# A change to a kernel

A Trainium2 kernel in Tile. Each change is traced through the code before it is run; then its result is given, and at the end why.

## The inputs

From the reference program:

~~~python
kernel_name = 'mk_perceiver_d1_seqx_r4_c046d2'
~~~

The reference program's inputs, by name, type and shape:

~~~text
x: float32 [128, 32, 512]
ctx_2048: float32 [128, 257, 512]
mask_BxSx4224_bf0: bool [128, 32, 1056]
L0_xattn_wq: float32 [512, 512]
L0_xattn_wk: float32 [512, 512]
L0_xattn_wv: float32 [512, 512]
L0_xattn_wo: float32 [512, 512]
L0_attn_attn_norm_w: float32 [512]
L0_attn_Wq: float32 [512, 512]
L0_attn_Wk: float32 [512, 512]
L0_attn_Wv: float32 [512, 512]
L0_attn_conv_q: float32 [512, 4]
L0_attn_conv_k: float32 [512, 4]
L0_attn_conv_v: float32 [512, 4]
L0_attn_Wbeta: float32 [32, 512]
L0_attn_out_norm_w: float32 [512]
L0_attn_Wout: float32 [512, 512]
L0_attn_mlp_norm_w: float32 [512]
L0_attn_Wgate: float32 [1408, 512]
L0_attn_Wup: float32 [1408, 512]
L0_attn_Wdown: float32 [512, 1408]
L0_ffn_w_gate: float32 [2048, 512]
L0_ffn_w_up: float32 [2048, 512]
L0_ffn_w_down: float32 [512, 2048]
~~~

## The kernel

This version passes the check below.

~~~python
import math
from contextlib import ExitStack
import concourse.bass as bass
import concourse.tile as tile
from concourse import mybir
from concourse.masks import make_identity
from concourse._compat import with_exitstack
FP = mybir.dt.float32
BF = mybir.dt.bfloat16
AF = mybir.ActivationFunctionType
ALU = mybir.AluOpType
AX = mybir.AxisListType
PSUM = bass.MemoryType.PSUM
DRAM = bass.MemoryType.DRAM
P = 128
D = 512
DC = D // P
NB = 128
T = 32
NT = NB * T
LC = 257
NK = LC + T
H = 32
HD = 16
TAPS = 4
FF = 1408
FC = FF // P
IF = 2048
IC = IF // P
LN_EPS = 1e-5
RMS_EPS = 1e-6
Q_EPS = 1e-5
MAGIC = 12582912.0
def bc(ap, n):
    return ap.unsqueeze(len(ap.shape)).to_broadcast([*ap.shape, n])
def pools(tc, *specs):
    stack = ExitStack()
    got = []
    for name, bufs, *space in specs:
        kw = {"space": space[0]} if space else {}
        got.append(stack.enter_context(tc.tile_pool(name=name, bufs=bufs, reuse_waits="tile", **kw)))
    return stack, got
class Ctx:
    def __init__(self, ctx, tc):
        self.tc, self.nc = tc, tc.nc
        nc = self.nc
        const = ctx.enter_context(tc.tile_pool(name="const", bufs=1))
        self.ident = const.tile([P, P], FP, name="ident")
        make_identity(nc, self.ident)
        self.identb = const.tile([P, P], BF, name="identb")
        nc.vector.tensor_copy(self.identb, self.ident)
        self.ones = const.tile([P, P], FP, name="ones")
        nc.vector.memset(self.ones, 1.0)
        self.ln_eps = const.tile([P, 1], FP, name="ln_eps")
        nc.vector.memset(self.ln_eps, LN_EPS)
        self.rms_eps = const.tile([P, 1], FP, name="rms_eps")
        nc.vector.memset(self.rms_eps, RMS_EPS)
    def mean_var(self, pool, x, mv):
        st = pool.tile([P, 6], FP, name="bn_st")
        self.nc.vector.bn_stats(st, x)
        self.nc.vector.bn_aggr(mv, st)
    def transposed(self, ps, x, ident, dtype=FP):
        rows, n = x.shape[0], x.shape[1] // P
        pt = ps.tile([P, n, rows], dtype, name="ps")
        for c in range(n):
            self.nc.tensor.transpose(pt[:, c, :], x[:, c * P : (c + 1) * P], ident[:rows, :rows])
        return pt
def load_rows(nc, dst, src):
    nc.sync.dma_start(dst, src.rearrange("(c p) n -> p c n", p=P))
def mixed(*steps):
    lists = [[0.0, total, s] for total, s in steps if s is not None]
    while lists:
        one = min(lists, key=lambda a: a[0] / a[1])
        cost = next(one[2], None)
        if cost is None:
            lists.remove(one)
        else:
            one[0] += cost
def part(steps, cost):
    done = 0.0
    while done < cost:
        c = next(steps, None)
        if c is None:
            return
        done += c
        yield c
def quantised_weights(g: Ctx, pool, st, ps, out, weights):
    nc = g.nc
    for (src, dst), sc in zip(weights, out):
        k, m = src.shape
        rows = src.rearrange("(c p) n -> p c n", p=P)
        pieces = [rows[:, c, n : n + D] for c in range(k // P) for n in range(0, m, D)]
        def load(piece):
            t = pool.tile([P, D], FP, name="raw", bufs=3)
            nc.sync.dma_start(t, piece)
            return t
        sums = st.tile([P, len(pieces)], FP, name="sums", bufs=1)
        for i, piece in enumerate(pieces):
            nc.vector.tensor_reduce(
                sums[:, i : i + 1], load(piece), AX.X, ALU.add, apply_absolute_value=True
            )
            yield
        tot = st.tile([P, 1], FP, name="tot", bufs=1)
        nc.vector.tensor_reduce(tot, sums, AX.X, ALU.add)
        pt = ps.tile([P, 1], FP, name="ps")
        nc.tensor.matmul(pt, g.ones, tot, start=True, stop=True)
        nc.vector.tensor_scalar(sc, pt, 1.0 / (k * m), Q_EPS, ALU.mult, ALU.max)
        inv = st.tile([P, 1], FP, name="inv", bufs=1)
        nc.vector.reciprocal(inv, sc)
        nc.vector.tensor_scalar_mul(sc, sc, 1.0 / 127.0)
        for i, piece in enumerate(pieces):
            t = load(piece)
            q = pool.tile([P, D], BF, name="qw")
            nc.vector.tensor_scalar(t, t, inv, 1.0, ALU.mult, ALU.min)
            nc.vector.tensor_scalar(t, t, -1.0, MAGIC, ALU.max, ALU.add)
            nc.vector.tensor_scalar(q, t, MAGIC, None, ALU.subtract)
            nc.gpsimd.dma_start(dst[:, i * D : (i + 1) * D], q)
            yield
def cross_attention(g: Ctx, x, ctx_kv, wqT, wkT, wvT, woT, x1, scales, ffn_weights):
    tc, nc = g.tc, g.nc
    SG = 512
    scale = 1.0 / math.sqrt(D)
    stack, (wp1, qp, wp2, sp, wp3, xp, cp, wk, st, ps) = pools(
        tc, ("a_w1", 1), ("a_q", 2), ("a_w2", 1), ("a_sg", 2), ("a_w3", 1), ("a_x", 8), ("a_ctx", 2),
        ("a_wk", 2), ("a_st", 4), ("a_ps", 8, PSUM),
    )
    with stack:
        def load_x(s):
            xt = []
            for i in range(SG // P):
                t = xp.tile([P, D], FP, name="xt")
                r = s * SG + i * P
                nc.sync.dma_start(t, x[r : r + P, :])
                xt.append(t)
            return xt
        def load_ctx(gi):
            b0 = gi * 4
            cx = cp.tile([P, 4, 2, D], FP, name="cx", bufs=3)
            nc.sync.dma_start(
                cx.rearrange("p b r d -> p b (r d)"),
                ctx_kv[b0 : b0 + 4, 0 : LC - 1, :].rearrange("b (p r) d -> p b (r d)", r=2),
            )
            cl = cp.tile([4, D], FP, name="cl")
            nc.sync.dma_start(cl, ctx_kv[b0 : b0 + 4, LC - 1, :])
            vx = cp.tile([T + 1, 4, D], FP, name="vx")
            nc.sync.dma_start(vx[T : T + 1], ctx_kv[b0 : b0 + 4, LC - 1, :].unsqueeze(0))
            return cx, cl, vx
        def keys(ctx_tiles, hT, kT, i):
            cx, cl, vx = ctx_tiles
            pv = ps.tile([P, D], FP, name="ps")
            for dc in range(DC):
                nc.tensor.matmul(
                    pv, hT[:, dc, i * P : (i + 1) * P], w["v"][:, dc, :],
                    start=dc == 0, stop=dc == DC - 1,
                )
            vn = wk.tile([P, D], FP, name="vn")
            nc.vector.tensor_copy(vn, pv)
            for j in range(4):
                nc.gpsimd.dma_start(vx[0:T, j, :], vn[j * T : (j + 1) * T, :])
            kall = cp.tile([P, DC, 4, NK], FP, name="kall", bufs=1)
            for j in range(4):
                for r in range(2):
                    pt = g.transposed(ps, cx[:, j, r, :], g.ident)
                    dst = kall[:, :, j, r * P : (r + 1) * P]
                    (nc.vector.tensor_copy if r else nc.scalar.copy)(dst, pt)
            pl = g.transposed(ps, cl, g.ident)
            nc.vector.tensor_copy(kall[:, :, :, NK - 1], pl)
            nc.gpsimd.tensor_copy(
                kall[:, :, :, 2 * P : 2 * P + T],
                kT[:, :, i * P : (i + 1) * P].rearrange("p c (b t) -> p c b t", b=4),
            )
            return kall
        def weights(kall, qT, i):
            sc = ps.tile([P, NK], FP, name="ps")
            for ec in range(DC):
                for j in range(4):
                    q0 = i * P + j * T
                    nc.tensor.matmul(
                        sc[j * T : (j + 1) * T, :], qT[:, ec, q0 : q0 + T], kall[:, ec, j, :],
                        start=ec == 0, stop=ec == DC - 1,
                    )
            nms = st.tile([P, 1], FP, name="nms")
            nc.vector.tensor_reduce(nms, sc, AX.X, ALU.max, negate=True)
            nc.vector.tensor_scalar_mul(nms, nms, scale)
            pr = wk.tile([P, NK], FP, name="pr")
            rs = st.tile([P, 1], FP, name="rs")
            nc.scalar.activation(pr, sc, AF.Exp, bias=nms, scale=scale, accum_out=rs)
            nc.vector.reciprocal(rs, rs)
            return pr, rs
        def turned(pr):
            pp = ps.tile([P, 3, P], FP, name="ps")
            for r in range(3):
                m = P if r < 2 else T + 1
                nc.tensor.transpose(pp[0:m, r, :], pr[:, r * P : r * P + m], g.ident)
            prT = wk.tile([P, 3, P], FP, name="prT")
            nc.scalar.copy(prT[:, 0:2, :], pp[:, 0:2, :])
            nc.vector.tensor_copy(prT[0 : T + 1, 2, :], pp[0 : T + 1, 2, :])
            return prT
        def values(cx, vx, prT, rinv):
            av = ps.tile([P, D], FP, name="ps")
            for r in range(3):
                for j in range(4):
                    js = slice(j * T, (j + 1) * T)
                    if r < 2:
                        lhsT, rhs = prT[:, r, js], cx[:, j, r, :]
                    else:
                        lhsT, rhs = prT[0 : T + 1, 2, js], vx[:, j, :]
                    nc.tensor.matmul(av[js, :], lhsT, rhs, start=r == 0, stop=r == 2)
            ao = wk.tile([P, D], FP, name="ao")
            nc.vector.tensor_scalar_mul(ao, av, rinv)
            return ao
        def flipped(ao):
            aoT = wk.tile([P, DC, P], FP, name="aoT")
            nc.scalar.copy(aoT, g.transposed(ps, ao, g.ident))
            return aoT
        def project(n, xt, aoT):
            po = ps.tile([P, D], FP, name="ps")
            for dc in range(DC):
                nc.tensor.matmul(
                    po, aoT[:, dc, :], w["o"][:, dc, :], start=dc == 0, stop=dc == DC - 1
                )
            xo = wk.tile([P, D], FP, name="xo")
            nc.vector.tensor_add(xo, po, xt)
            nc.gpsimd.dma_start(x1[n * P : (n + 1) * P, :], xo)
        xt = load_x(0)
        loaded, quantised = {0: load_ctx(0), 1: load_ctx(1)}, None
        soft, out = None, None
        w = {}
        for n, src, wp in (("q", wqT, wp1), ("k", wkT, wp1), ("v", wvT, wp2), ("o", woT, wp3)):
            w[n] = wp.tile([P, DC, D], FP, name=f"w{n}")
            load_rows(nc, w[n], src)
        for s in range(NT // SG):
            mv = st.tile([P, SG // P, 2], FP, name="mv")
            for i in range(SG // P):
                g.mean_var(st, xt[i], mv[:, i, :])
            rstd = st.tile([P, SG // P], FP, name="rstd")
            nc.scalar.activation(rstd, mv[:, :, 1], AF.Sqrt, bias=g.ln_eps)
            nc.vector.reciprocal(rstd, rstd)
            hT = sp.tile([P, DC, SG], FP, name="hT")
            for i in range(SG // P):
                xn = wk.tile([P, D], FP, name="xn")
                nc.vector.tensor_scalar(
                    xn, xt[i], mv[:, i, 0:1], rstd[:, i : i + 1], ALU.subtract, ALU.mult
                )
                nc.scalar.copy(hT[:, :, i * P : (i + 1) * P], g.transposed(ps, xn, g.ident))
            qT = sp.tile([P, DC, SG], FP, name="qT", bufs=1)
            kT = sp.tile([P, DC, SG], FP, name="kT", bufs=1)
            for wn, dst in ((w["q"], qT), (w["k"], kT)):
                for ec in range(DC):
                    pp = ps.tile([P, SG], FP, name="ps")
                    for dc in range(DC):
                        nc.tensor.matmul(
                            pp, wn[:, dc, ec * P : (ec + 1) * P], hT[:, dc, :],
                            start=dc == 0, stop=dc == DC - 1,
                        )
                    (nc.vector.tensor_copy if ec % 2 else nc.scalar.copy)(dst[:, ec, :], pp)
            if quantised is None:
                quantised = quantised_weights(g, qp, st, ps, scales, ffn_weights)
            xt_next = load_x(s + 1) if s + 1 < NT // SG else None
            for i in range(SG // P):
                n = s * (SG // P) + i
                kept = loaded.pop(n)
                kall = keys(kept, hT, kT, i)
                if soft is not None:
                    m, xm, (cx, _, vx), pr, rs = soft
                    prT = turned(pr)
                if out is not None:
                    project(*out)
                    out = None
                if soft is not None:
                    ao = values(cx, vx, prT, rs)
                if n + 2 < NT // P:
                    loaded[n + 2] = load_ctx(n + 2)
                for _ in range(2):
                    next(quantised, None)
                got = weights(kall, qT, i)
                if soft is not None:
                    out = m, xm, flipped(ao)
                for _ in range(2):
                    next(quantised, None)
                soft = n, xt[i], kept, *got
            xt = xt_next
        project(*out)
        m, xm, (cx, _, vx), pr, rs = soft
        project(m, xm, flipped(values(cx, vx, turned(pr), rs)))
SG = 512
NG = NT // SG
GT = SG // P
GB = SG // T
H4 = 4
NC8 = H // H4
HH = 8
TB = 256
NTL = TB // P
SOLVE = 82.0
def scaled_rows(nc, wp, name, norm, ws, engine=None):
    mul = engine.mul if engine else nc.vector.tensor_scalar_mul
    nw = wp.tile([P, DC], FP, name=name, bufs=1)
    nc.sync.dma_start(nw, norm.rearrange("(c p) -> p c", p=P))
    for t in ws:
        for dc in range(DC):
            mul(t[:, dc, :], t[:, dc, :], nw[:, dc : dc + 1])
class Substitution:
    def __init__(self, g, pool, ld, vd, ud):
        self.nc, self.pool, self.ld, self.vd, self.ud = g.nc, pool, ld, vd, ud
    def solve(self, gi):
        nc = self.nc
        L = self.pool.tile([P, T, H4, T + 1], FP, name="L")
        nc.sync.dma_start(
            L.rearrange("p s h t -> p (s h t)"),
            self.ld[gi].rearrange("c (b s) f -> (c b) (s f)", s=T),
        )
        W = self.pool.tile([P, T, H4, HD], FP, name="W", bufs=2)
        nc.sync.dma_start(
            W.rearrange("p t h v -> p (t h v)"),
            self.vd[gi].rearrange("c (b t) f -> (c b) (t f)", t=T),
        )
        for s in range(T):
            nc.vector.tensor_mul(W[:, s], W[:, s], bc(L[:, s, :, T], HD))
            n = T - 1 - s
            if n:
                pr = self.pool.tile([P, T - 1, H4, HD], FP, name="pr")
                nc.vector.tensor_mul(
                    pr[:, 0:n],
                    bc(L[:, s, :, s + 1 : T].rearrange("p h t -> p t h"), HD),
                    W[:, s].unsqueeze(1).to_broadcast([P, n, H4, HD]),
                )
                yield 0.3 + 0.07 * n
                nc.vector.tensor_sub(W[:, s + 1 :], W[:, s + 1 :], pr[:, 0:n])
            yield 0.1 + 0.07 * n
        nc.gpsimd.dma_start(
            self.ud[gi].rearrange("c (b t) f -> (c b) (t f)", t=T),
            W.rearrange("p t h v -> p (t h v)"),
        )
def delta_products(
    g: Ctx, x1, stats, norm_w, wqT, wkT, wvT, conv_q, conv_k, conv_v, wbT, heads, headsT, causal,
    ld, vd, pd, beside,
):
    tc, nc = g.tc, g.nc
    KT = 256
    stack, (xp, wp1, wk1, wp, st, wk, wp2, wk2, wp3, wk3, psp, psn, ps, psg) = pools(
        tc, ("b_x", 4), ("b_w1", 1), ("b_h", 2), ("b_w", 1), ("b_st", 4), ("b_k", 2), ("b_w2", 1),
        ("b_v", 1), ("b_m", 2), ("b_g", 3), ("b_pp", 3, PSUM), ("b_pn", 1, PSUM), ("b_ps", 2, PSUM),
        ("b_pg", 2, PSUM),
    )
    with stack:
        w, cw = {}, {}
        for n, src, p in (("k", wkT, wp1), ("q", wqT, wp1), ("v", wvT, wp2)):
            w[n] = p.tile([P, DC, D], FP, name=f"w{n}")
            load_rows(nc, w[n], src)
        w["b"] = wp.tile([P, DC, H], FP, name="wb")
        load_rows(nc, w["b"], wbT)
        for n, src in (("q", conv_q), ("k", conv_k), ("v", conv_v)):
            cw[n] = wp.tile([P, DC, TAPS], FP, name=f"cw{n}")
            nc.sync.dma_start(cw[n], src.rearrange("(c p) j -> p c j", p=P))
        hs = wp.tile([P, DC, H], FP, name="hs")
        nc.sync.dma_start(hs, heads.rearrange("(c p) h -> p c h", p=P))
        hsT = wp.tile([2 * H, DC, P], FP, name="hsT")
        for n in range(2):
            nc.sync.dma_start(hsT[n * H : (n + 1) * H], headsT.rearrange("h (c p) -> h c p", p=P))
        cm = wp.tile([P, T], FP, name="cm")
        nc.sync.dma_start(cm, causal)
        scaled_rows(nc, wp, "nw", norm_w, [w["k"], w["q"], w["v"], w["b"]])
        eps2 = wp.tile([P, 1], FP, name="eps2")
        nc.vector.memset(eps2, LN_EPS * RMS_EPS)
        tiny = wp.tile([P, 1], FP, name="tiny")
        nc.vector.memset(tiny, 1e-30)
        kqm = [wp3.tile([P, HH, 2, KT], FP, name=f"kqm{i}", bufs=1) for i in range(3)]
        for t in kqm:
            nc.gpsimd.memset(t, 0.0)
        turn = {"kqm": 0}
        def take(name, of):
            turn[name] += 1
            return of[turn[name] % len(of)]
        def load(gi):
            mv, _ = stats[gi]
            xt = []
            for i in range(GT):
                xt.append(xp.tile([P, D], FP, name="xt"))
                r0 = gi * SG + i * P
                nc.sync.dma_start(xt[i], x1[r0 : r0 + P, :])
                g.mean_var(st, xt[i], mv[:, i, :])
            return xt
        def factors(gi):
            mv, rs = stats[gi]
            nc.scalar.activation(rs[:, :, 0], mv[:, :, 1], AF.Sqrt, bias=g.ln_eps)
            nc.scalar.activation(
                rs[:, :, 1], mv[:, :, 1], AF.Sqrt, bias=eps2, scale=1.0 + RMS_EPS
            )
            nc.vector.reciprocal(rs, rs)
        def channels(hT, n, ec, dst):
            pp = psp.tile([P, GB, T], FP, name="pp")
            for dc in range(DC):
                nc.tensor.matmul(
                    pp.rearrange("p b t -> p (b t)"), w[n][:, dc, ec * P : (ec + 1) * P],
                    hT[:, dc, :], start=dc == 0, stop=dc == DC - 1,
                )
            acc = wk.tile([P, GB, T], FP, name="acc", bufs=3)
            nc.scalar.activation(acc, pp, AF.Copy, scale=cw[n][:, ec, TAPS - 1 : TAPS])
            for d in range(1, TAPS):
                nc.vector.scalar_tensor_tensor(
                    acc[:, :, d:], pp[:, :, : T - d], cw[n][:, ec, TAPS - 1 - d : TAPS - d],
                    acc[:, :, d:], ALU.mult, ALU.add,
                )
            nc.scalar.activation(acc, acc, AF.Silu)
            nc.scalar.activation(dst, acc.rearrange("p b t -> p (b t)"), AF.Silu)
        def lengths(kq, pn, ec):
            sq = wk.tile([P, 2, SG], FP, name="sq")
            nc.scalar.activation(sq, kq[:, ec], AF.Square)
            for n in range(2):
                nc.tensor.matmul(
                    pn[n * H : (n + 1) * H], hs[:, ec, :], sq[:, n],
                    start=ec == 0, stop=ec == DC - 1,
                )
        def store_v(gi, ec, v2):
            pv = ps.tile([P, GT, P], FP, name="ps")
            for i in range(GT):
                nc.tensor.transpose(pv[:, i, :], v2[:, i * P : (i + 1) * P], g.ident)
            vt = wk2.tile([P, GT, P], FP, name="vt", bufs=1)
            nc.scalar.copy(vt, pv)
            for c in range(2):
                nc.gpsimd.dma_start(
                    vd[gi, 2 * ec + c].rearrange("(i p) f -> p i f", p=P),
                    vt[:, :, c * P // 2 : (c + 1) * P // 2],
                )
        def unit(kq, rn, ec):
            for n in range(2):
                pr = ps.tile([P, SG], FP, name="ps")
                ns = slice(n * H, (n + 1) * H)
                nc.tensor.matmul(pr, hsT[ns, ec, :], rn[ns], start=True, stop=True)
                nc.vector.tensor_mul(kq[:, ec, n, :], kq[:, ec, n, :], pr)
        def masked(kq, ec, n):
            m = take("kqm", kqm)
            for h in range(HH):
                rows = slice(h * HD, (h + 1) * HD)
                nc.sync.dma_start(m[rows, h], kq[rows, ec, :, n * KT : (n + 1) * KT])
            return m
        def products(gi, kq, beta, ec, i, m):
            pg = psg.tile([P, HH, 2, T], FP, name="pg")
            for j in range(4):
                js = slice(j * T, (j + 1) * T)
                t0 = i * P + j * T
                nc.tensor.matmul(
                    pg[js], kq[:, ec, 0, t0 : t0 + T],
                    m[:, :, :, t0 % KT : t0 % KT + T], start=True, stop=True,
                )
            gk = wk3.tile([P, HH, T + 1], FP, name="gk")
            nc.scalar.copy(gk[:, :, 0:T], pg[:, :, 0, :])
            nc.gpsimd.tensor_copy(gk[:, :, T], beta[:, i, ec * HH : (ec + 1) * HH])
            nc.gpsimd.dma_start(
                ld[gi, 2 * ec : 2 * ec + 2, i * P : (i + 1) * P, :].rearrange("c r f -> r c f"),
                gk.rearrange("p (c h) t -> p c (h t)", c=2),
            )
            gq = wk3.tile([P, HH, T], FP, name="gq")
            nc.vector.tensor_mul(
                gq, pg[:, :, 1, :], cm.unsqueeze(1).to_broadcast([P, HH, T])
            )
            nc.gpsimd.dma_start(pd[gi, i, ec], gq.rearrange("p h t -> p (h t)"))
        pieces = [(ec, n) for ec in range(DC) for n in range(SG // KT)]
        per = KT // P
        todo = [(n, ec) for ec in range(DC) for n in "kq"] + [("v", ec) for ec in range(DC)]
        made, rows = {}, {}
        def a_round(gi):
            new, old = gi < NG, gi >= 1
            if old:
                kq0, rn0, beta0 = made.pop(gi - 1)
            held = []
            if new:
                mv, rs = stats[gi]
                xt = rows.pop(gi)
                hT = wk1.tile([P, DC, SG], FP, name="hT", bufs=1)
            for i in range(GT):
                if new:
                    hn = wk1.tile([P, D], FP, name="hn")
                    nc.vector.tensor_scalar(
                        hn, xt[i], mv[:, i, 0:1], rs[:, i, 1:2], ALU.subtract, ALU.mult
                    )
                    nc.scalar.copy(hT[:, :, i * P : (i + 1) * P], g.transposed(ps, hn, g.ident))
                if old:
                    unit(kq0, rn0, i)
                    while len(held) < len(kqm) and pieces[len(held)][0] <= i:
                        held.append(masked(kq0, *pieces[len(held)]))
                yield 3
            if new:
                beta = st.tile([P, GT, H], FP, name="beta", bufs=2)
                kq = wk3.tile([P, DC, 2, SG], FP, name="kq", bufs=2)
                pn = psn.tile([2 * H, SG], FP, name="pn")
                rn = wk.tile([2 * H, SG], FP, name="rn", bufs=1)
                made[gi] = kq, rn, beta
            v = {}
            done = 0
            for j, (n, ec) in enumerate(todo):
                if new:
                    if n == "v":
                        v[ec] = wk2.tile([P, SG], FP, name="v2", bufs=2)
                        channels(hT, n, ec, v[ec])
                    else:
                        channels(hT, n, ec, kq[:, ec, "kq".index(n), :])
                    if 3 <= j <= 9 and j % 2:
                        lengths(kq, pn, (j - 3) // 2)
                    if j == 6 and gi + 1 < NG:
                        rows[gi + 1] = load(gi + 1)
                    if j in (1, 3, 5, 7):
                        i = j // 2
                        pb = ps.tile([P, H], FP, name="ps")
                        for dc in range(DC):
                            nc.tensor.matmul(
                                pb, hT[:, dc, i * P : (i + 1) * P], w["b"][:, dc, :],
                                start=dc == 0, stop=dc == DC - 1,
                            )
                        nc.scalar.activation(beta[:, i, :], pb, AF.Tanh, scale=0.5)
                    if j == 8:
                        nc.vector.tensor_scalar(beta, beta, 0.5, 0.5, ALU.mult, ALU.add)
                    if j == 9:
                        nc.scalar.activation(rn, pn, AF.Sqrt, bias=tiny[0 : 2 * H])
                        nc.vector.reciprocal(rn, rn)
                        nc.vector.tensor_scalar_min(rn, rn, 1e12)
                        if gi + 1 < NG:
                            factors(gi + 1)
                    if ec and n == "v":
                        store_v(gi, ec - 1, v.pop(ec - 1))
                if old:
                    upto = (j + 1) * GT * DC // len(todo)
                    while done < upto:
                        k = done // per
                        c, half = pieces[k]
                        products(gi - 1, kq0, beta0, c, half * per + done % per, held[k])
                        done += 1
                        if done % per == 0 and len(held) < len(pieces):
                            held.append(masked(kq0, *pieces[len(held)]))
                yield 5
            if new:
                store_v(gi, DC - 1, v.pop(DC - 1))
        rows[0] = load(0)
        factors(0)
        for gi in range(NG + 1):
            mixed((3.0 * GT + 5.0 * len(todo), a_round(gi)), *beside(gi))
def delta_out_mlp(
    g: Ctx, x1, stats, onorm_w, woT, pd, ud, norm_w, wgT, wuT, wdT, x2, solving
):
    tc, nc = g.tc, g.nc
    NBL = NT // TB
    stack, (bp, wp1, wk, wp2, wk2, wp, mp, xp, st, ps, psn, psm) = pools(
        tc, ("c_b", 1), ("c_w1", 1), ("c_wk", 2), ("c_w2", 1), ("c_h", 2), ("c_w", 1), ("c_m", 1),
        ("c_x", 3 * NTL), ("c_st", 4), ("c_ps", 2, PSUM), ("c_pn", 1, PSUM), ("c_pm", 5, PSUM),
    )
    with stack:
        pe = [bp.tile([P, 2, 4, HH, T], FP, name=f"pe{i}") for i in range(2)]
        um = [bp.tile([P, H // 2, 2, 2 * HD], FP, name=f"um{i}") for i in range(2)]
        for t in (*pe, *um):
            nc.gpsimd.memset(t, 0.0)
        wg = wp1.tile([P, DC, FF], FP, name="wg")
        wo = wk.tile([P, DC, D], FP, name="wo", bufs=1)
        load_rows(nc, wo, woT)
        wu = wp2.tile([P, DC, FF], FP, name="wu")
        scaled_rows(nc, st, "onw", onorm_w, [wo])
        wd = wp.tile([P, FC, D], FP, name="wd")
        inv_d = wp.tile([P, 1], FP, name="inv_d")
        nc.vector.memset(inv_d, 1.0 / D)
        turn = {"pe": 0, "um": 0}
        ready = {}
        def take(name, of):
            turn[name] += 1
            return of[turn[name] % len(of)]
        def back(b):
            gi, i0 = b * TB // SG, b * NTL % GT
            mv, rs = stats[gi]
            oT = wk.tile([P, NTL, DC, P], FP, name="oT", bufs=1)
            pm = psn.tile([P, NTL], FP, name="pm")
            xs = []
            for i in range(NTL):
                gt = i0 + i
                u = wk.tile([P, D], FP, name="u")
                nc.sync.dma_start(
                    u.rearrange("p (c f) -> p c f", c=NC8),
                    ud[gi, :, gt * P : (gt + 1) * P, :].rearrange("c r f -> r c f"),
                )
                m = take("um", um)
                uv = u.rearrange("p (a e v) -> p a e v", e=2, v=HD)
                for e in range(2):
                    nc.gpsimd.tensor_copy(m[:, :, e, e * HD : (e + 1) * HD], uv[:, :, e, :])
                po = ps.tile([P, DC, P], FP, name="ps")
                for c in range(DC):
                    if c % 2 == 0:
                        q2 = take("pe", pe)
                        for j in range(4):
                            js = slice(j * T, (j + 1) * T)
                            nc.sync.dma_start(
                                q2[js, :, j].rearrange("r c h t -> r c (h t)"),
                                pd[gi, gt, c : c + 2, js].rearrange("c r f -> r c f"),
                            )
                    q = q2[:, c % 2]
                    for e in range(2):
                        for a in range(4):
                            nc.tensor.matmul(
                                po[a * 32 : (a + 1) * 32, c, :].rearrange("p (j t) -> p j t", t=T),
                                m[:, 4 * c + a, e, :], q[:, :, 2 * a + e, :],
                                start=e == 0, stop=e == 1,
                            )
                xs.append(xp.tile([P, D], FP, name="xs"))
                r0 = b * TB + i * P
                nc.sync.dma_start(xs[i], x1[r0 : r0 + P, :])
                nc.scalar.copy(oT[:, i], po)
                yield 2
                osq = wk.tile([P, DC, P], FP, name="sq")
                nc.scalar.activation(osq, po, AF.Square)
                nc.vector.tensor_add(osq[:, 0:2], osq[:, 0:2], osq[:, 2:4])
                nc.vector.tensor_add(osq[:, 0], osq[:, 0], osq[:, 1])
                nc.tensor.matmul(pm[:, i : i + 1], osq[:, 0], inv_d, start=True, stop=True)
                yield 2
            ro = st.tile([P, NTL], FP, name="ro")
            nc.scalar.activation(ro, pm, AF.Sqrt, bias=g.rms_eps)
            nc.vector.reciprocal(ro, ro)
            ms = st.tile([P, NTL], FP, name="ms")
            ys = []
            for i in range(NTL):
                y = wk.tile([P, D], FP, name="y")
                nc.vector.tensor_scalar(
                    y, xs[i], mv[:, i0 + i, 0:1], rs[:, i0 + i, 0:1], ALU.subtract, ALU.mult
                )
                pw = ps.tile([P, D], FP, name="ps")
                for dc in range(DC):
                    nc.tensor.matmul(
                        pw, oT[:, i, dc, :], wo[:, dc, :], start=dc == 0, stop=dc == DC - 1
                    )
                nc.vector.scalar_tensor_tensor(y, pw, ro[:, i : i + 1], y, ALU.mult, ALU.add)
                sq = wk.tile([P, D], FP, name="sq")
                nc.scalar.activation(sq, y, AF.Square, accum_out=ms[:, i : i + 1])
                nc.gpsimd.tensor_add(xs[i], xs[i], y)
                ys.append(y)
                yield 2
            r = st.tile([P, NTL], FP, name="r")
            nc.scalar.activation(r, ms, AF.Sqrt, bias=g.rms_eps, scale=1.0 / D)
            nc.vector.reciprocal(r, r)
            hT = wk2.tile([P, DC, TB], FP, name="hT")
            for i in range(NTL):
                nc.vector.tensor_scalar_mul(ys[i], ys[i], r[:, i : i + 1])
                nc.scalar.copy(hT[:, :, i * P : (i + 1) * P], g.transposed(ps, ys[i], g.ident))
                yield 2
            ready[b] = hT, xs
        def mlp(b):
            hT, xs = ready.pop(b)
            mT = mp.tile([P, FC, TB], FP, name="mT")
            for fc in range(FC):
                fs = slice(fc * P, (fc + 1) * P)
                pg = psm.tile([P, TB], FP, name="pm")
                for dc in range(DC):
                    nc.tensor.matmul(pg, wg[:, dc, fs], hT[:, dc, :], start=dc == 0, stop=dc == DC - 1)
                pu = psm.tile([P, TB], FP, name="pm")
                for dc in range(DC):
                    nc.tensor.matmul(pu, wu[:, dc, fs], hT[:, dc, :], start=dc == 0, stop=dc == DC - 1)
                sg = wk2.tile([P, TB], FP, name="sg")
                nc.scalar.activation(sg, pg, AF.Silu)
                nc.vector.tensor_mul(mT[:, fc, :], pu, sg)
                yield 3.5
            for i in range(NTL):
                pd = psm.tile([P, D], FP, name="pm")
                for fc in range(FC):
                    nc.tensor.matmul(
                        pd, mT[:, fc, i * P : (i + 1) * P], wd[:, fc, :],
                        start=fc == 0, stop=fc == FC - 1,
                    )
                xo = wk2.tile([P, D], FP, name="xo")
                nc.vector.tensor_add(xo, pd, xs[i])
                r0 = b * TB + i * P
                nc.gpsimd.dma_start(x2[r0 : r0 + P, :], xo)
                yield 9.5
        first = back(0)
        for _ in range(2):
            next(first)
        for t, src in ((wg, wgT), (wu, wuT), (wd, wdT)):
            load_rows(nc, t, src)
        scaled_rows(nc, st, "mnw", norm_w, [wg, wu], nc.scalar)
        mixed((16.0, first))
        for b in range(NBL):
            mixed(
                (3.5 * FC + 9.5 * NTL, mlp(b)),
                (16.0, back(b + 1) if b + 1 < NBL else None),
                *solving(b),
            )
def hadamard_ffn(g: Ctx, x2, had, ffn, out):
    tc, nc = g.tc, g.nc
    c1, c2 = 1.0 / math.sqrt(D), 1.0 / math.sqrt(IF)
    NG = IF // D
    stack, (st, xp, mp1, wk, wk1, mp, ps) = pools(
        tc, ("d_st", 6), ("d_x", 10), ("d_m1", 2), ("d_wk", 3), ("d_wk1", 3), ("d_m", 2),
        ("d_ps", 8, PSUM),
    )
    with tc.tile_pool(name="d_w", bufs=1, side="right", reuse_waits="tile") as wp, stack:
        w = []
        for i, (dst, sc) in enumerate(ffn):
            w.append((wp.tile([P, IF * D // P], BF, name=f"wq{i}"), sc))
            nc.sync.dma_start(w[i][0], dst)
        (wg, sg), (wu, su), (wd, sd) = w
        wg = wg.rearrange("p (c n) -> p c n", c=DC)
        wu = wu.rearrange("p (c n) -> p c n", c=DC)
        wd = wd.rearrange("p (c n) -> p c n", c=IC)
        hd = wp.tile([P, P], FP, name="hd")
        nc.sync.dma_start(hd, had)
        magic = wp.tile([P, 1], FP, name="magic")
        nc.vector.memset(magic, MAGIC)
        def load(i):
            t = xp.tile([P, D], FP, name="xt")
            nc.sync.dma_start(t, x2[i * P : (i + 1) * P, :])
            return t
        def butterflies(a, b):
            n = a.shape[1] // P
            step = 1
            while step < n:
                i = a.rearrange("p (a c d) -> p a c d", c=2, d=step * P)
                o = b.rearrange("p (a c d) -> p a c d", c=2, d=step * P)
                nc.vector.tensor_add(o[:, :, 0, :], i[:, :, 0, :], i[:, :, 1, :])
                nc.vector.tensor_sub(o[:, :, 1, :], i[:, :, 0, :], i[:, :, 1, :])
                a, b, step = b, a, 2 * step
            return a
        def rotated(xT, c0):
            pr = ps.tile([P, D], FP, name="ps")
            for c in range(DC):
                nc.tensor.matmul(
                    pr[:, c * P : (c + 1) * P], xT[:, c0 + c, :], hd, start=True, stop=True
                )
            return pr
        def scales(mx, c):
            m = st.tile([P, 1], FP, name="m")
            nc.vector.tensor_scalar(m, mx, c, Q_EPS, ALU.mult, ALU.max)
            qs = st.tile([P, 1], FP, name="qs")
            nc.vector.reciprocal(qs, m)
            nc.vector.tensor_scalar_mul(qs, qs, 127.0 * c)
            return m, qs
        def rounded(q, pr, qs):
            t = wk.tile([P, D], FP, name="t")
            nc.scalar.activation(t, pr, AF.Identity, bias=magic, scale=qs)
            nc.vector.tensor_scalar(q, t, MAGIC, None, ALU.subtract)
        def statistics(i):
            mv = st.tile([P, 4, 2], FP, name="mv")
            for k in range(4):
                g.mean_var(st, x[i + k], mv[:, k, :])
            rstd = st.tile([P, 4], FP, name="rstd")
            nc.scalar.activation(rstd, mv[:, :, 1], AF.Sqrt, bias=g.ln_eps)
            nc.vector.reciprocal(rstd, rstd)
            for k in range(4):
                stats[i + k] = mv[:, k, 0:1], rstd[:, k : k + 1]
        def normed(i):
            mean, rstd = stats.pop(i)
            z = wk1.tile([P, D], FP, name="z")
            nc.vector.tensor_scalar(z, x[i], mean, rstd, ALU.subtract, ALU.mult)
            z = butterflies(z, wk1.tile([P, D], FP, name="zb"))
            zT = wk1.tile([P, DC, P], FP, name="zT")
            nc.scalar.copy(zT, g.transposed(ps, z, g.ident))
            return rotated(zT, 0)
        def integers(pr):
            mx = st.tile([P, 1], FP, name="mx")
            nc.vector.tensor_reduce(mx, pr, AX.X, ALU.max, apply_absolute_value=True)
            m, qs = scales(mx, c1)
            q = wk1.tile([P, D], BF, name="q")
            rounded(q, pr, qs)
            qT = wk1.tile([P, DC, P], BF, name="qT")
            nc.scalar.copy(qT, g.transposed(ps, q, g.identb, BF))
            f = st.tile([P, 2], FP, name="f")
            nc.vector.tensor_mul(f[:, 0:1], m, sg)
            nc.vector.tensor_mul(f[:, 1:2], m, su)
            return qT, f
        def middle(qT, f):
            m = mp.tile([P, IF], FP, name="m")
            for k in range(NG):
                ks = slice(k * D, (k + 1) * D)
                pg = ps.tile([P, D], FP, name="ps")
                for dc in range(DC):
                    nc.tensor.matmul(pg, qT[:, dc, :], wg[:, dc, ks], start=dc == 0, stop=dc == DC - 1)
                pu = ps.tile([P, D], FP, name="ps")
                for dc in range(DC):
                    nc.tensor.matmul(pu, qT[:, dc, :], wu[:, dc, ks], start=dc == 0, stop=dc == DC - 1)
                s = wk.tile([P, D], FP, name="s")
                nc.scalar.activation(s, pg, AF.Silu, scale=f[:, 0:1])
                nc.vector.scalar_tensor_tensor(m[:, ks], pu, f[:, 1:2], s, ALU.mult, ALU.mult)
            return m
        def rotate(m):
            mT = mp.tile([P, IC, P], FP, name="mT")
            for k in range(NG):
                pt = g.transposed(ps, m[:, k * D : (k + 1) * D], g.ident)
                nc.scalar.copy(mT[:, k * DC : (k + 1) * DC, :], pt)
            return [rotated(mT, k * DC) for k in range(NG)]
        def last_integers(pr):
            mx = st.tile([P, NG], FP, name="mx4")
            for k in range(NG):
                nc.vector.tensor_reduce(
                    mx[:, k : k + 1], pr[k], AX.X, ALU.max, apply_absolute_value=True
                )
            mx1 = st.tile([P, 1], FP, name="mx")
            nc.vector.tensor_reduce(mx1, mx, AX.X, ALU.max)
            mm, qs = scales(mx1, c2)
            q = mp1.tile([P, IF], BF, name="q2")
            for k in range(NG):
                rounded(q[:, k * D : (k + 1) * D], pr[k], qs)
            f = st.tile([P, 1], FP, name="fd")
            nc.vector.tensor_mul(f, mm, sd)
            return q, f
        def finish(i, x, q, f):
            qT = mp1.tile([P, IC, P], BF, name="q2T")
            for k in range(2):
                pt = g.transposed(ps, q[:, k * IF // 2 : (k + 1) * IF // 2], g.identb, BF)
                nc.scalar.copy(qT[:, k * IC // 2 : (k + 1) * IC // 2, :], pt)
            pd = ps.tile([P, D], FP, name="ps")
            for c in range(IC):
                nc.tensor.matmul(pd, qT[:, c, :], wd[:, c, :], start=c == 0, stop=c == IC - 1)
            xo = wk.tile([P, D], FP, name="xo")
            nc.vector.scalar_tensor_tensor(xo, pd, f, x, ALU.mult, ALU.add)
            nc.gpsimd.dma_start(out[i * P : (i + 1) * P, :], xo)
        n = NT // P
        x, stats = {i: load(i) for i in range(4)}, {}
        statistics(0)
        f, m, q = integers(normed(0)), {}, {}
        for i in range(n + 2):
            if i % 4 == 1 and i + 3 < n:
                for k in range(4):
                    x[i + 3 + k] = load(i + 3 + k)
                statistics(i + 3)
            if i < n:
                m[i] = middle(*f)
            if i + 1 < n:
                pr = normed(i + 1)
            if 0 <= i - 1 < n:
                pr4 = rotate(m.pop(i - 1))
            if i + 1 < n:
                f = integers(pr)
            if i < n:
                m[i] = butterflies(m[i], mp.tile([P, IF], FP, name="mb"))
            if 0 <= i - 2:
                finish(i - 2, x.pop(i - 2), *q.pop(i - 2))
            if 0 <= i - 1 < n:
                q[i - 1] = last_integers(pr4)
@with_exitstack
def perceiver_block(
    ctx: ExitStack, tc: tile.TileContext,
    x, ctx_kv, xwqT, xwkT, xwvT, xwoT,
    attn_norm_w, wqT, wkT, wvT, conv_q, conv_k, conv_v, wbT, out_norm_w, woT,
    mlp_norm_w, wgT, wuT, wdT, fgT, fuT, fdT, had, heads, headsT, causal, out,
):
    g = Ctx(ctx, tc)
    nc = tc.nc
    dram = ctx.enter_context(tc.tile_pool(name="dram", bufs=1, space=DRAM))
    x1 = dram.tile([NT, D], FP, name="x1")
    x2 = dram.tile([NT, D], FP, name="x2")
    ld = dram.tile([NG, NC8, GB * T, H4 * (T + 1)], FP, name="ld")
    vd = dram.tile([NG, NC8, GB * T, H4 * HD], FP, name="vd")
    ud = dram.tile([NG, NC8, GB * T, H4 * HD], FP, name="ud")
    pd = dram.tile([NG, GT, DC, P, HH * T], FP, name="pd")
    fq = [dram.tile([P, IF * D // P], BF, name=f"fq{i}") for i in range(3)]
    keep = ctx.enter_context(tc.tile_pool(name="keep", bufs=1))
    scales = [keep.tile([P, 1], FP, name=f"sc{i}") for i in range(3)]
    stats = [
        (keep.tile([P, GT, 2], FP, name=f"mv{i}"), keep.tile([P, GT, 2], FP, name=f"rs{i}"))
        for i in range(NG)
    ]
    cross_attention(
        g, x, ctx_kv, xwqT, xwkT, xwvT, xwoT, x1, scales, list(zip((fgT, fuT, fdT), fq))
    )
    with tc.tile_pool(name="s_l", bufs=1, side="right", reuse_waits="tile") as sp:
        substitution = Substitution(g, sp, ld, vd, ud)
        running = {}
        def solving(g0, half):
            if half == 0:
                running[g0] = substitution.solve(g0)
                return [(SOLVE / 2, part(running[g0], SOLVE / 2))]
            return [(SOLVE / 2, running.pop(g0))]
        def beside_products(gi):
            if gi == 2:
                running[0] = substitution.solve(0)
            if 2 <= gi < NG:
                share = SOLVE / (NG - 2)
                return [(share, part(running[0], share) if gi < NG - 1 else running.pop(0))]
            return solving(1, 0) if gi == NG else []
        def beside_mlp(b):
            if b == 0:
                return solving(1, 1)
            return solving(2 + (b - 1) // 2, (b - 1) % 2) if 2 + (b - 1) // 2 < NG else []
        delta_products(
            g, x1, stats, attn_norm_w, wqT, wkT, wvT, conv_q, conv_k, conv_v, wbT,
            heads, headsT, causal, ld, vd, pd, beside_products,
        )
        delta_out_mlp(
            g, x1, stats, out_norm_w, woT, pd, ud, mlp_norm_w, wgT, wuT, wdT, x2, beside_mlp
        )
    hadamard_ffn(g, x2, had, list(zip(fq, scales)), out)
def hadamard(n):
    import numpy as np
    h = np.ones((1, 1), np.float32)
    while len(h) < n:
        h = np.block([[h, h], [h, -h]])
    return h
def kernel(**inputs):
    import numpy as _np
    import concourse.bacc as _bacc
    import concourse.tile as _tile
    from concourse import mybir as _mybir
    from concourse.bass_utils import run_bass_kernel_spmd as _run
    def t(name):
        return _np.ascontiguousarray(_np.asarray(inputs[name]).T)
    def a(name):
        return _np.ascontiguousarray(inputs[name])
    given = {
        "x": a("x").reshape(NT, D),
        "ctx": a("ctx_2048"),
        **{f"x_{n}T": t(f"L0_xattn_{n}") for n in ("wq", "wk", "wv", "wo")},
        "attn_norm": a("L0_attn_attn_norm_w"),
        **{f"{n}T": t(f"L0_attn_{n}") for n in ("Wq", "Wk", "Wv")},
        **{n: a(f"L0_attn_{n}") for n in ("conv_q", "conv_k", "conv_v")},
        "WbetaT": t("L0_attn_Wbeta"),
        "out_norm": a("L0_attn_out_norm_w"),
        "WoutT": t("L0_attn_Wout"),
        "mlp_norm": a("L0_attn_mlp_norm_w"),
        **{f"{n}T": t(f"L0_attn_{n}") for n in ("Wgate", "Wup", "Wdown")},
        **{f"f_{n}T": t(f"L0_ffn_{n}") for n in ("w_gate", "w_up", "w_down")},
        "had": hadamard(P),
        "heads": _np.kron(_np.eye(H), _np.ones((HD, 1))).astype(_np.float32),
        "headsT": _np.kron(_np.eye(H), _np.ones((1, HD))).astype(_np.float32),
        "causal": _np.tile(_np.triu(_np.ones((T, T))), (P // T, 1)).astype(_np.float32),
    }
    nc = _bacc.Bacc("TRN2", target_bir_lowering=False, num_devices=1)
    arrays, args = {}, []
    for name, v in given.items():
        arrays[f"in_{name}_dram"] = v
        args.append(
            nc.dram_tensor(
                f"in_{name}_dram", v.shape, _mybir.dt.from_np(v.dtype), kind="ExternalInput"
            ).ap()
        )
    out = nc.dram_tensor("out_0_dram", (NT, D), _mybir.dt.float32, kind="ExternalOutput").ap()
    with _tile.TileContext(nc) as tc:
        perceiver_block(tc, *args, out)
    r = _run(nc, [arrays], core_ids=[0])
    return _np.asarray(r.results[0]["out_0_dram"]).reshape(NB, T, D)
~~~

## The check

Each version is built for the chip and then run in the instruction-level simulator with its race detector on. The run must end, and the outputs must be finite and agree with the reference within bounds. A version can fail by a data race, a semaphore race, a deadlock, NaN or inf, wrong values, a read of memory that it has not written, or a refusal by the build. The simulator fills memory that was never written with NaN and refuses most reads of bytes that still belong to an earlier tile. Tile gives a tile its slot at its first write; tiles of one tag take their slots in the order in which the code first writes them, while other ready work may be reordered; a deadlock over slots is found when the kernel is built. The race detector takes semaphore waits and drains, with what follows from them, as order. Queue order serves between TensorE's matmuls and transposes, except in the row-tile case below; on another engine it does not order a compute instruction's write after an earlier compute instruction's read, whatever the distance. It also counts as data races, when nothing orders them, two engines on one PSUM bank and 32-partition quadrant, reads included; two matmuls from different row tiles of one tiling mode into one bank and quadrant; and two Pool instructions in which different Q7 cores both read or both write the same 16 partitions, the cores being counted from each operand's start partition. A wait on an engine's compute instruction covers its earlier compute instructions. Most reads of SBUF or PSUM bytes last written under another tensor's name are refused, padding included.

## Change 1, to the kernel above

~~~diff
--- before.py
+++ after.py
@@ -76,6 +76,16 @@
             lists.remove(one)
         else:
             one[0] += cost
+def butterflies(nc, a, b):
+    n = a.shape[1] // P
+    step = 1
+    while step < n:
+        i = a.rearrange("p (a c d) -> p a c d", c=2, d=step * P)
+        o = b.rearrange("p (a c d) -> p a c d", c=2, d=step * P)
+        nc.vector.tensor_add(o[:, :, 0, :], i[:, :, 0, :], i[:, :, 1, :])
+        nc.vector.tensor_sub(o[:, :, 1, :], i[:, :, 0, :], i[:, :, 1, :])
+        a, b, step = b, a, 2 * step
+    return a
 def part(steps, cost):
     done = 0.0
     while done < cost:
@@ -536,7 +546,7 @@
         for gi in range(NG + 1):
             mixed((3.0 * GT + 5.0 * len(todo), a_round(gi)), *beside(gi))
 def delta_out_mlp(
-    g: Ctx, x1, stats, onorm_w, woT, pd, ud, norm_w, wgT, wuT, wdT, x2, solving
+    g: Ctx, x1, stats, onorm_w, woT, pd, ud, norm_w, wgT, wuT, wdT, x2, z2, mv2, solving
 ):
     tc, nc = g.tc, g.nc
     NBL = NT // TB
@@ -662,8 +672,13 @@
                     )
                 xo = wk2.tile([P, D], FP, name="xo")
                 nc.vector.tensor_add(xo, pd, xs[i])
-                r0 = b * TB + i * P
-                nc.gpsimd.dma_start(x2[r0 : r0 + P, :], xo)
+                n = b * NTL + i
+                nc.gpsimd.dma_start(x2[n * P : (n + 1) * P, :], xo)
+                g.mean_var(st, xo, mv2[:, n, :])
+                z = wk2.tile([P, D], FP, name="z", bufs=1)
+                nc.vector.tensor_scalar(z, xo, mv2[:, n, 0:1], None, ALU.subtract)
+                z = butterflies(nc, z, wk2.tile([P, D], FP, name="zb", bufs=1))
+                nc.gpsimd.dma_start(z2[n * P : (n + 1) * P, :], z)
                 yield 9.5
         first = back(0)
         for _ in range(2):
@@ -678,12 +693,12 @@
                 (16.0, back(b + 1) if b + 1 < NBL else None),
                 *solving(b),
             )
-def hadamard_ffn(g: Ctx, x2, had, ffn, out):
+def hadamard_ffn(g: Ctx, x2, z2, mv2, had, ffn, out):
     tc, nc = g.tc, g.nc
     c1, c2 = 1.0 / math.sqrt(D), 1.0 / math.sqrt(IF)
     NG = IF // D
     stack, (st, xp, mp1, wk, wk1, mp, ps) = pools(
-        tc, ("d_st", 6), ("d_x", 10), ("d_m1", 2), ("d_wk", 3), ("d_wk1", 3), ("d_m", 2),
+        tc, ("d_st", 6), ("d_x", 4), ("d_m1", 2), ("d_wk", 3), ("d_wk1", 3), ("d_m", 2),
         ("d_ps", 8, PSUM),
     )
     with tc.tile_pool(name="d_w", bufs=1, side="right", reuse_waits="tile") as wp, stack:
@@ -699,20 +714,10 @@
         nc.sync.dma_start(hd, had)
         magic = wp.tile([P, 1], FP, name="magic")
         nc.vector.memset(magic, MAGIC)
-        def load(i):
-            t = xp.tile([P, D], FP, name="xt")
-            nc.sync.dma_start(t, x2[i * P : (i + 1) * P, :])
+        def load(i, src, name):
+            t = xp.tile([P, D], FP, name=name)
+            nc.sync.dma_start(t, src[i * P : (i + 1) * P, :])
             return t
-        def butterflies(a, b):
-            n = a.shape[1] // P
-            step = 1
-            while step < n:
-                i = a.rearrange("p (a c d) -> p a c d", c=2, d=step * P)
-                o = b.rearrange("p (a c d) -> p a c d", c=2, d=step * P)
-                nc.vector.tensor_add(o[:, :, 0, :], i[:, :, 0, :], i[:, :, 1, :])
-                nc.vector.tensor_sub(o[:, :, 1, :], i[:, :, 0, :], i[:, :, 1, :])
-                a, b, step = b, a, 2 * step
-            return a
         def rotated(xT, c0):
             pr = ps.tile([P, D], FP, name="ps")
             for c in range(DC):
@@ -725,33 +730,24 @@
             nc.vector.tensor_scalar(m, mx, c, Q_EPS, ALU.mult, ALU.max)
             qs = st.tile([P, 1], FP, name="qs")
             nc.vector.reciprocal(qs, m)
-            nc.vector.tensor_scalar_mul(qs, qs, 127.0 * c)
+            nc.vector.tensor_scalar(qs, qs, c, 127.0, ALU.mult, ALU.mult)
             return m, qs
         def rounded(q, pr, qs):
             t = wk.tile([P, D], FP, name="t")
             nc.scalar.activation(t, pr, AF.Identity, bias=magic, scale=qs)
             nc.vector.tensor_scalar(q, t, MAGIC, None, ALU.subtract)
-        def statistics(i):
-            mv = st.tile([P, 4, 2], FP, name="mv")
-            for k in range(4):
-                g.mean_var(st, x[i + k], mv[:, k, :])
-            rstd = st.tile([P, 4], FP, name="rstd")
-            nc.scalar.activation(rstd, mv[:, :, 1], AF.Sqrt, bias=g.ln_eps)
-            nc.vector.reciprocal(rstd, rstd)
-            for k in range(4):
-                stats[i + k] = mv[:, k, 0:1], rstd[:, k : k + 1]
-        def normed(i):
-            mean, rstd = stats.pop(i)
-            z = wk1.tile([P, D], FP, name="z")
-            nc.vector.tensor_scalar(z, x[i], mean, rstd, ALU.subtract, ALU.mult)
-            z = butterflies(z, wk1.tile([P, D], FP, name="zb"))
+        def statistics(ns):
+            nc.scalar.activation(rstd[:, ns], mv2[:, ns, 1], AF.Sqrt, bias=g.ln_eps)
+            nc.vector.reciprocal(rstd[:, ns], rstd[:, ns])
+            nc.vector.tensor_scalar_mul(rstd[:, ns], rstd[:, ns], c1)
+        def turned(i):
             zT = wk1.tile([P, DC, P], FP, name="zT")
-            nc.scalar.copy(zT, g.transposed(ps, z, g.ident))
+            nc.scalar.copy(zT, g.transposed(ps, z.pop(i), g.ident))
             return rotated(zT, 0)
-        def integers(pr):
+        def integers(i, pr):
             mx = st.tile([P, 1], FP, name="mx")
             nc.vector.tensor_reduce(mx, pr, AX.X, ALU.max, apply_absolute_value=True)
-            m, qs = scales(mx, c1)
+            m, qs = scales(mx, rstd[:, i : i + 1])
             q = wk1.tile([P, D], BF, name="q")
             rounded(q, pr, qs)
             qT = wk1.tile([P, DC, P], BF, name="qT")
@@ -807,24 +803,28 @@
             nc.vector.scalar_tensor_tensor(xo, pd, f, x, ALU.mult, ALU.add)
             nc.gpsimd.dma_start(out[i * P : (i + 1) * P, :], xo)
         n = NT // P
-        x, stats = {i: load(i) for i in range(4)}, {}
-        statistics(0)
-        f, m, q = integers(normed(0)), {}, {}
+        late = n - NTL
+        rstd = wp.tile([P, n], FP, name="rstd")
+        z = {i: load(i, z2, "zt") for i in range(3)}
+        x = {}
+        statistics(slice(0, late))
+        f, m, q = integers(0, turned(0)), {}, {}
         for i in range(n + 2):
-            if i % 4 == 1 and i + 3 < n:
-                for k in range(4):
-                    x[i + 3 + k] = load(i + 3 + k)
-                statistics(i + 3)
+            if i + 3 < n:
+                z[i + 3] = load(i + 3, z2, "zt")
             if i < n:
+                x[i] = load(i, x2, "xt")
                 m[i] = middle(*f)
+            if i == n // 2:
+                statistics(slice(late, n))
             if i + 1 < n:
-                pr = normed(i + 1)
+                pr = turned(i + 1)
             if 0 <= i - 1 < n:
                 pr4 = rotate(m.pop(i - 1))
             if i + 1 < n:
-                f = integers(pr)
+                f = integers(i + 1, pr)
             if i < n:
-                m[i] = butterflies(m[i], mp.tile([P, IF], FP, name="mb"))
+                m[i] = butterflies(nc, m[i], mp.tile([P, IF], FP, name="mb"))
             if 0 <= i - 2:
                 finish(i - 2, x.pop(i - 2), *q.pop(i - 2))
             if 0 <= i - 1 < n:
@@ -845,9 +845,11 @@
     vd = dram.tile([NG, NC8, GB * T, H4 * HD], FP, name="vd")
     ud = dram.tile([NG, NC8, GB * T, H4 * HD], FP, name="ud")
     pd = dram.tile([NG, GT, DC, P, HH * T], FP, name="pd")
+    z2 = dram.tile([NT, D], FP, name="z2")
     fq = [dram.tile([P, IF * D // P], BF, name=f"fq{i}") for i in range(3)]
     keep = ctx.enter_context(tc.tile_pool(name="keep", bufs=1))
     scales = [keep.tile([P, 1], FP, name=f"sc{i}") for i in range(3)]
+    mv2 = keep.tile([P, NT // P, 2], FP, name="mvx")
     stats = [
         (keep.tile([P, GT, 2], FP, name=f"mv{i}"), keep.tile([P, GT, 2], FP, name=f"rs{i}"))
         for i in range(NG)
@@ -879,9 +881,10 @@
             heads, headsT, causal, ld, vd, pd, beside_products,
         )
         delta_out_mlp(
-            g, x1, stats, out_norm_w, woT, pd, ud, mlp_norm_w, wgT, wuT, wdT, x2, beside_mlp
+            g, x1, stats, out_norm_w, woT, pd, ud, mlp_norm_w, wgT, wuT, wdT, x2, z2, mv2,
+            beside_mlp,
         )
-    hadamard_ffn(g, x2, had, list(zip(fq, scales)), out)
+    hadamard_ffn(g, x2, z2, mv2, had, list(zip(fq, scales)), out)
 def hadamard(n):
     import numpy as np
     h = np.ones((1, 1), np.float32)
~~~

### Trace

1. Hunks in order.
 - `butterflies(nc, a, b)` moves to module level, body unchanged.
 - `delta_out_mlp` takes `z2, mv2`. After `xo` it adds `mean_var` into `mv2[:, n, :]`, tags `z` and `zb` (bufs 1) in `c_h`, tag `bn_st` in `c_st`, and a Pool DMA to `z2`.
 - `hadamard_ffn` takes the same two; `d_x` goes from 10 to 4 slots with tags `zt` and `xt`. `load` takes a source and a name.
 - `scales` accepts a `[P, 1]` factor; `statistics` fills a `[P, 32]` tile `rstd`; `normed` becomes `turned`; `integers` takes an index.
 - The main loop has a new prefetch order. The top level adds DRAM `z2` and keep tile `mvx`.

2. Is there SBUF space in `delta_out_mlp`? Bytes per partition:
 - `c_b`: pe 2×8192, um 2×4096 = 24576. `c_w1` = 22528. `c_w2` = 22528.
 - `c_wk`: wo 8192, oT 4096, u, sq and y 4096 each = 24576.
 - `c_h`: hT 8192, sg 2048, xo 4096, new z and zb 4096 = 18432.
 - `c_w` = 22560, `c_m` = 11264, `c_x` = 12288, `c_st` about 576 with the new `bn_st`. Left subtotal 159328.
 - `s_l`: L 16896, W 16384, pr 7936 = 41216. const about 1344, keep 96 + 256 + 512 = 864.
 - Total 202752. The Trainium skill's SBUF page gives about 208 KiB usable, 212992, so about 10 KiB remain.

3. Space in `hadamard_ffn`: `d_x` is 8×2048 against 10×2048 before, `d_wk1` loses z and zb (12288), and `d_w` gains 128 for `rstd`. The total shrinks.

4. Do names collide? `keep` has bufs 1 and already holds a tile named `mv2` for `i == 2` in `stats`. The new one is `name="mvx"`, so it has its own slot. `z2` is unique in `dram`. Inside `mlp`, `n` is not used by any other line; `pd` there is the local PSUM tile, as before. In `hadamard_ffn`, `NTL` is the module constant 2, and the local `NG` does not touch it.

5. Trace the new block for b=0, i=0: n=0. `nc.vector.tensor_add(xo, pd, xs[i])` writes xo; `bn_stats` reads 512 fp32 values, and `bn_aggr` writes `mv2[:, 0, :]`. Then z = xo − mean with a pointer scalar in SBUF. The skill warns that a VectorE statistic read by the next op is stale without a semaphore; here both are recorded tile accesses, and Tile makes the wait. For b=15, i=1, n=31, the last row block. `mixed` runs each `mlp(b)` generator to exhaustion, so all 32 columns and all 32 blocks of x2 and z2 are written.

6. Which tile does `butterflies` return? With n = 512/128 = 4: step 1 reads z and writes zb; the swap gives a=zb. Step 2 reads zb and writes z; the swap gives a=z, step 4 ends. It returns z, fully written: at step 2, d=256, the halves cover 512 columns. The rearrange gives a=2, c=2, d=128 at step 1, and a=1, c=2, d=256 at step 2. The DMA thus reads a complete tile. Each op reads one tile and writes another, with all start partitions 0, so the different-quadrant hang condition on two SBUF inputs is not met.

7. Could bufs=1 deadlock? The second z is first written after the first z's last reader, the Pool DMA to z2. For its data, that DMA waits on DVE work traced earlier. Every data or slot wait here points backwards in trace order, including through the Pool queue shared with `back` and `solve`, so no cycle forms.

8. Now the z prefetch. Before the loop, z = 0,1,2 occupy three of four `zt` slots, and `turned(0)` pops 0. At i=0, z[3] takes slot 3. At i=1, z[4] reuses z[0]'s slot, whose transposes were traced in `turned(0)`. At i=15, z[18] reuses that of z[14], turned at i=13. At i=28, z[31] loads; at i=29 and later nothing loads. `turned(31)` at i=30 finds key 31. No key is missing.

9. The x slots: x[i] is loaded at i and popped by `finish(i - 2, ...)` at i+2. At i=4, x[4] reuses x[0]'s slot, whose finish was traced at i=2. Live at most i, i−1, i−2, which is three of four. At i=32 and 33 nothing loads, and finish takes 30 and 31. `q` keys: q[i−1] is set at i and popped at i+1, unchanged.

10. Is `rstd` written before each read? `late` = 32−2 = 30. `statistics(slice(0, 30))` precedes `integers(0, …)`; column 30 is first read at i=29, and columns 30 and 31 are written at i=16. The activation reads `mv2[:, ns, 1]`, a step-2 SBUF pattern of shape [128, 30] or [128, 2], matching its output, with bias `[P,1]`. Writing columns 30:32 while column 17 is being used touches disjoint bytes, and any dependency that Tile draws points backward.

11. Algebra. Before: pr = H(x−μ)r, m = max(c1·max|pr|, eps), qs = 127·c1/m. Now pr′ = pr/r and c = r·c1, with r positive. Then m = max(mx′·r·c1, eps) is the same, and qs = (1/m)·c·127, so pr′·qs = pr·c1·127/m. The products `f` use m, which is equal. In `last_integers`, c is the float c2, giving qs·c2·127 as before. Is a double factor of c1 hiding? `statistics` multiplies by c1 once, and `integers` passes no other c1. The magic rounding may flip a rare tie by one step from altered fp32 rounding, a small quantisation change.

12. Operand legality of `nc.vector.tensor_scalar(m, mx, c, Q_EPS, ALU.mult, ALU.max)`: a pointer scalar in SBUF with an immediate, which the Vector page allows. `tensor_scalar(qs, qs, c, 127.0, …)` is the same form. The transposes take fp32 z from `xt`-like tiles with the fp32 identity, as before.

13. PSUM is untouched: same tags and counts; no new engine reads a bank in `mlp`, since mean_var reads xo in SBUF. The new Pool work is DMA only, so it adds no cross-core compute pair. Reads of z2 and x2 on sync wait for the Pool DMAs by DRAM tile dependency; nothing rests on queue order.

14. Weighing: no fault was found. The riskiest new access is the load of `z2` written from a single-slot z, closed by `butterflies` returning z and by Tile's tracked dependencies; next is `rstd` columns 30 and 31, closed by `if i == n // 2: statistics(slice(late, n))`. The remaining doubt is rounding flips against the bounds. The forecast is a pass.

Verdict before the run: it passes the check (chance of passing: 90 in 100).

### Result

The version passed the check. It also gave the right result on a Trainium2 chip.

## Why change 1 passed

A near version deadlocked:

~~~text
DeadlockException: Deadlock detected!
Tile mv2_89 (needed by I-11191, InstBNStatsAggregate from kernel.py::61) is waiting for a slot of tag 'mv2' (without tag= or offset=, a tile's tag is its name) of pool 'keep' (bufs=1); all of that tag's slots are held by mv2_94.
Tile xs_12174 (needed by I-12175, InstDMACopy from kernel.py::612) is waiting for a slot of tag 'xs' (without tag= or offset=, a tile's tag is its name) of pool 'c_x' (bufs=6); all of that tag's slots are held by xs_10914, xs_11034, xs_11348, xs_11468, xs_11740, xs_11860.
[cut]
~~~

From that version to this one:

~~~diff
--- before.py
+++ after.py
@@ -850,5 +850,5 @@
     keep = ctx.enter_context(tc.tile_pool(name="keep", bufs=1))
     scales = [keep.tile([P, 1], FP, name=f"sc{i}") for i in range(3)]
-    mv2 = keep.tile([P, NT // P, 2], FP, name="mv2")
+    mv2 = keep.tile([P, NT // P, 2], FP, name="mvx")
     stats = [
         (keep.tile([P, GT, 2], FP, name=f"mv{i}"), keep.tile([P, GT, 2], FP, name=f"rs{i}"))
~~~

The likeliest place to break was the pool `keep`, which has `bufs=1`. There `stats` makes a tile `name=f"mv{i}"`, so `i` = 2 already uses the tag `mv2`. The statistics tile added by the change is declared before `stats`, yet it is first written only in `mlp`, by `g.mean_var(st, xo, mv2[:, n, :])`. The line `name="mvx"` gives it a tag and slot of its own.

The near version named it `"mv2"`. Its message says that `mv2_89`, needed by the `InstBNStatsAggregate`, waits for a slot of tag `mv2` held by `mv2_94`. The second is the `stats[2]` tile, written first in `delta_products` and still read by `back(4)` and `back(5)`. Those come after `mlp(0)`, which needs the slot. The message also shows the six `xs` slots full and a seventh tile waiting, which likely closes the cycle because `back` cannot advance to release `mv2_94`; the cut message does not show every link.

The deciding rule is in the message: without a tag or offset, a tile's tag is its name. That slots are given at first write, which lets the later-declared tile go first, is a stated rule of the check. The rest of the restructured FFN ran to a correct result, on the chip as well.

The trace in hindsight. Step 4 decided it: `keep` already holds an `mv2` for `i == 2`, and `mvx` has its own slot. It stopped at the collision without following it to a deadlock, and step 14 ranked the `z2` load and `rstd` columns as riskier.

One false detail, in step 7: `xo` has readers "two DMAs or DVE ops". On step 7: one DMA reads `xo`, the one to `x2`, plus `bn_stats` and the `tensor_scalar` that makes `z`; the other DMA reads `z`. The conclusion of that step stands.

The space sum of step 2 recounts to 202752 bytes, and the indices of steps 8 to 10 hold. The pass settles the rounding doubt of step 11 for these inputs.

To carry over. When a change adds a long-lived tile to a `bufs=1` pool, expand every f-string name in that pool and compare it with the new one. In such a pool a shared tag gives the one slot to whichever tile is written first, and the other waits for that tile's last access, read or write.
